# A change to a kernel

A Trainium2 kernel in raw Bass. Each change is traced through the code before it is run; then its result is given, and at the end why.

## The inputs

The reference program's inputs, by name, type and shape:

~~~text
x: float32 [4096, 128]
adj: float32 [4096, 4096]
L0_gnn_d_list: float32 [3, 4096]
L0_gnn_weight: float32 [128, 128]
L0_gnn_filt: float32 [3, 4096]
L0_gnn_bias: float32 [128]
L1_gnn_t: float32 [1]
L1_gnn_alpha: float32 [1]
L1_gnn_W: float32 [128, 128]
L1_gnn_b: float32 [128]
L2_gnn_W1: float32 [128, 128]
L2_gnn_b1: float32 [128]
L2_gnn_W2: float32 [128, 128]
L2_gnn_b2: float32 [128]
L3_gnn_W: float32 [128, 256]
L3_gnn_b: float32 [128]
~~~

## The kernel

This version passes the check below. Parts that the changes do not touch are left out, as marked.

~~~python
from contextlib import ExitStack
import concourse.bass as bass
from concourse import mybir
F32 = mybir.dt.float32
F16 = mybir.dt.float16
BF16 = mybir.dt.bfloat16
U32 = mybir.dt.uint32
ALU = mybir.AluOpType
ACT = mybir.ActivationFunctionType
AXX = mybir.AxisListType.X
# ... lines 11 to 17 stand in the diff
ROW_PIECES = 2
X_PARTS = 4
TOP = 4
WIDE = 4
WIDE5 = 6
REGION_TILES = 5
TILE_SLOTS = 8
LATE_ORDER = [4, 3, 2, 0, 1]
# ... lines 26 to 39 stand in the diff
OPERAND = [0, 1, 0, 1, 1, 0]
def gnn_kernel(nc, x, adj, d_list, w0, filt, bias0, alpha, w1, b1, wz, bz, w2, b2, w3, b3, out):
    N, D = x.shape
    JD = d_list.shape[0]
    KT = N // P
# ... lines 45 to 52 stand in the diff
    x_dram[0] = x
    y_dram = nc.dram_tensor("y_scratch", [N, D], F32).ap()
    part_dram = nc.dram_tensor("part_scratch", [NCH, P, CHUNK], F32).ap()
    with ExitStack() as ctx:
        def sb(name, shape, dt):
            return ctx.enter_context(nc.sbuf_tensor(name, shape, dt))
        def ps(name, shape, dt=F32):
            return ctx.enter_context(nc.psum_tensor(name, shape, dt))
        def sem(name):
            return ctx.enter_context(nc.semaphore(name))
        kept = sb("kept", [P, NCH, KEPT, 2, CHUNK], F16)
        slot_elems = UNIT * 2 * CHUNK
        nat_elems = TPC * CHUNK * 2
        region = sb("region", [P, 4 * nat_elems + 2 * slot_elems], F16)
        ring = [region[:, s * slot_elems:(s + 1) * slot_elems].rearrange("p (k h n) -> p k h n", k=UNIT, h=2)
                for s in range(UPC)]
# ... lines 69 to 71 left out
        stage = [s.rearrange("p (k h n) -> p k h n", k=UNIT, h=2) for s in stage_flat]
        region_elems = 4 * nat_elems + 2 * slot_elems
        near_end = UPC * slot_elems
# ... lines 75 to 93 left out
        xin = sb("xin", [P, TPC, D], F32)
# ... lines 95 to 116 left out
        rs_part = [sb(f"rs_part{b}", [P, NAT_UNITS, TPC], F32) for b in range(2)]
# ... lines 118 to 135 left out
        S = bias[3][:, :].rearrange("p (t r) -> p t r", r=TOP)
# ... lines 137 to 151 left out
        def late_acc(p, c):
            if p == 4:
                return wide[c] if c < WIDE else pt[c % 2][:, :]
            return wide5[c] if c < len(wide5) else wide[c - len(wide5)]
# ... lines 156 to 160 left out
        rows_summed_act, rows_summed_dve = sem("rows_summed_act"), sem("rows_summed_dve")
        tr_done, high_done, low_done = sem("tr_done"), sem("high_done"), sem("low_done")
        stage_used = sem("stage_used")
        stage_stored = [[sem(f"stage_stored{s}_{part}") for part in range(len(STORES))] for s in range(2)]
        unit_loaded = [sem(f"unit_loaded{s}") for s in range(UPC)]
        unit_used = sem("unit_used")
        acc_full, hT_ready, nat_full, nat_read = sem("acc_full"), sem("hT_ready"), sem("nat_full"), sem("nat_read")
        xT_full, xT_ready, zT_read = sem("xT_full"), sem("xT_ready"), sem("zT_read")
        xin_loaded, xin_free = sem("xin_loaded"), sem("xin_free")
        var_ready, std_ready, yop_ready = sem("var_ready"), sem("std_ready"), sem("yop_ready")
# ... lines 171 to 177 left out
        near_full, near_copied, near_used = sem("near_full"), sem("near_copied"), sem("near_used")
# ... lines 179 to 181 left out
        y_stored = [sem(f"y_stored{b}") for b in range(2)]
        tile_loaded = [sem(f"tile_loaded{s}") for s in range(TILE_SLOTS)]
        tile_used = sem("tile_used")
        late_loaded_unit = [sem(f"late_loaded_unit{s}") for s in range(UPC)]
        late_used = sem("late_used")
        res_loaded = sem("res_loaded")
        gath_used, x3_used = sem("gath_used"), sem("x3_used")
        x3_loaded = [sem(f"x3_loaded{t}") for t in range(X3_BUFFERS)]
        gath_loaded = [sem(f"gath_loaded{t}") for t in range(TPC)]
        def nth(passes, p, c):
            return passes.index(p) * NCH + c + 1
        ALL = [0, 1, 2, 3, 4, 5]
        XT = [2, 3, 4, 5]
        XTS = [2, 4, 5]
        XIN = [1, 2, 4, 5]
        XINL = [1, 2]
# ... lines 198 to 220 stand in the diff
            for c in range(unrolled):
                body(c, c % 2, c // 2)
            with eng.Fori(unrolled // 2, NCH // 2) as pair:
                body(pair * 2, 0, pair)
                body(pair * 2 + 1, 1, pair)
        def first(c):
            return isinstance(c, int) and c == 0
        def rows(t, c):
            return t[bass.ds(c * CHUNK, CHUNK), :].rearrange("(t p) f -> p t f", p=P)
        def per_row(v, c):
            return v[:, bass.ds(c * TPC, TPC)].unsqueeze(2).to_broadcast([P, TPC, D])
# ... lines 232 to 242 left out
        def _(sp):
            def load_natural(c, par, m):
                for u in range(NAT_UNITS):
                    s = u % 4
                    if not (isinstance(c, int) and c == 0 and u < 4):
                        before = c * NAT_UNITS + (u - 4) + 1
                        sp.wait_ge(tr_done, before * TPC)
                        sp.nop(nofuse=True)
                        sp.wait_ge(rows_summed_dve, before * ROW_PIECES)
                        sp.nop(nofuse=True)
                        sp.wait_ge(rows_summed_act, before * ROW_PIECES)
                    sp.dma_start(nat[s], adj[bass.ds(c * CHUNK, CHUNK), u * CHUNK:(u + 1) * CHUNK]
                                 .rearrange("(t p) k -> p t k", p=P)).then_inc(nat_loaded[s], 16)
                    if first(c) and u < X_PARTS:
                        q = slice(u * XT_PART, (u + 1) * XT_PART)
                        sp.dma_start(x0[:, q, :], x.rearrange("(t p) f -> p t f", p=P)[:, q, :]
                                     ).then_inc(x0_loaded[u], 16)
            each_chunk(sp, load_natural)
            def early_slot(u):
                done = (NCH - 1) * NAT_UNITS + min(6 + u, NAT_UNITS)
                sp.wait_ge(tr_done, done * TPC)
# ... lines 264 to 272 stand in the diff
                        sp.wait_ge(stage_stored[s][part], 16 * units)
            for k, (c, u, k0) in enumerate(UNITS1):
                if c == 0:
# ... lines 276 to 296 stand in the diff
                each_chunk(sp, units)
            stream(2)
            stream(3)
            sp.wait_ge(acc_full, 4 * NCH)
            def load_late(k):
                p, c, u = LATE[k]
                slot = LATE_SLOTS[k]
                if slot in LATE_SLOTS[:k]:
# ... lines 305 to 314 stand in the diff
                        sp.wait_ge(tile_used, n - TILE_SLOTS + 1)
# ... lines 316 to 330 stand in the diff
            pool.memset(ident[:, :], 0.0).then_inc(ident_made, 1)
            pool.memset(ones3[:, :], 0.0).then_inc(ident_made, 1)
            pool.memset(eps_ln[:, :], 1e-5).then_inc(consts, 1)
            pool.memset(eps_d2[:, :], 1e-10).then_inc(consts, 1)
            pool.memset(gath_all[:, :, :, :], 0.0).then_inc(consts, 1)
            pool.wait_ge(ident_made, 2)
            pool.memset(ones3[0:3, :], 1.0).then_inc(consts, 1)
            pool.affine_select(out=ident[:, :], in_=ident[:, :], compare_op=ALU.not_equal, fill=1.0, base=0,
                               pattern=[[-1, P]], channel_multiplier=1).then_inc(ident_made, 1)
            for dst, src in PARAM_LOADS[1::2]:
                pool.dma_start(dst, src).then_inc(par_loaded[1], 16)
            def store_units(c, par, m):
# ... lines 343 to 349 stand in the diff
                                       stage_flat[s][:, cols]).then_inc(stage_stored[s][part], 16)
            each_chunk(pool, store_units)
            def load_xin(p, source, c, first):
                if not first:
                    pool.wait_ge(xin_free, nth(XIN, p, c) - 1)
                pool.nop(nofuse=True)
                pool.dma_start(xin[:, :, :], rows(source, c)).then_inc(xin_loaded, 16)
            def residual_pass(p, source):
                if p > 1:
                    pool.wait_ge(xout_stored, 16 * nth(XIN, p, -1))
                each_chunk(pool, lambda c, par, m: load_xin(p, source, c, p == 1 and isinstance(c, int) and c == 0))
            for c in range(NCH):
                if c == 2:
                    pool.wait_ge(part_stored, 16 * (NCH - 2))
                if c > 2:
                    pool.wait_ge(hT_ready, nth(ALL, 1, c - 1))
                if c >= 2:
                    pool.dma_start(xT[:, :], part_dram[c, :, :]).then_inc(part_loaded, 16)
                load_xin(1, x_dram[0], c, c == 0)
            residual_pass(2, x_dram[1])
            pool.wait_ge(xout_stored, 16 * nth(XIN, 2, NCH - 1))
            for dst, src in [(w2_sb[:, :], w2), (bias[4][:, :], b2.partition_broadcast(P)),
                             (bias[5][:, :], b3.partition_broadcast(P))]:
                pool.dma_start(dst, src).then_inc(late_loaded, 16)
            def load_x2(g):
                pool.dma_start(x2_in[g % 2], rows(x_dram[2], g)).then_inc(x2_loaded[g % 2], 16)
            pool.wait_ge(acc_full, 4 * NCH)
# ... lines 377 to 383 left out
            def distances(g_tiles, g):
                pool.wait_ge(near_used, (g + 1) * TPC)
# ... lines 386 to 402 left out
            def low_y(g_tiles, g):
                pool.wait_ge(yhi_ready, g + 1)
                pool.wait_ge(xT_full, nth(XT, 4, g))
# ... lines 406 to 410 left out
                nc.gpsimd.tensor_tensor(yop[1][:, 1, g_tiles, :], x2, yop[1][:, 0, g_tiles, :], ALU.subtract
                                        ).then_inc(yop_ready, 1)
            for g in range(NCH):
# ... lines 414 to 416 left out
                pool.dma_start(rows(y_dram, g), yw[g % 2]).then_inc(y_stored[g % 2], 16)
                if g + 2 < NCH:
                    pool.wait_ge(yop_ready, nth(YOP, "y", g))
                    pool.wait_ge(xT_full, nth(XT, 4, g))
# ... lines 421 to 425 left out
            pool.wait_ge(near_used, KT)
            for b in range(2):
                pool.wait_ge(y_stored[b], 16 * NCH // 2)
            for c in range(NCH):
                for t in range(TPC):
                    if c > 0:
                        pool.wait_ge(gath_used, (c - 1) * TPC + t + 1)
                    if c > 0 or t >= 2:
                        before = c * TPC + t - 2
                        pool.wait_ge(gath_loaded[before % TPC], 16 * TOP * (before // TPC + 1))
                    for r in range(TOP):
                        pool.indirect_dma_start(gath[t][:, r, :], None, y_dram,
                                                bass.IndirectOffsetOnAxis(ap=idx8(c * TPC + t)[:, r:r + 1], axis=0)
# ... lines 439 to 445 left out
        def act_epilogue(act, p, c, par):
            n = nth(ALL, p, c)
            if p in (2, 5):
                act.wait_ge(xT_full, nth(XT, p, c))
                if not (p == 2 and isinstance(c, int) and c == 0):
# ... lines 451 to 455 left out
            if p in (0, 3, 4, 5) or (p == 1 and isinstance(c, int) and c < 2):
                act.wait_ge(acc_full, n)
                if not (p == 0 and isinstance(c, int) and c == 0):
                    act.wait_ge(nat_full, n - 1)
                nc.scalar.activation(hT[:, :], late_acc(p, c) if p >= 4 else acc[par][:, :], ACT.Copy,
# ... lines 461 to 466 left out
            target = {1: x_dram[1], 2: x_dram[2], 4: x_dram[3], 5: out}[p]
            act.wait_ge(xout_ready, nth(XIN, p, c))
            act.nop(nofuse=True)
            act.dma_start(rows(target, c), xout[:, :, :]).then_inc(xout_stored, 16)
        @block.scalar
        def _(act):
            for dst, src in PARAM_LOADS[::2]:
                act.dma_start(dst, src).then_inc(par_loaded[0], 16)
            act.wait_ge(consts, 3)
            def split_high(c, par, m):
# ... lines 477 to 496 stand in the diff
                        n = c * NAT_UNITS * ROW_PIECES + u * ROW_PIECES + t // 2
                        if t == 1:
                            act.wait_ge(nat_loaded[u % 4], 16 * (c * 2 + u // 4 + 1))
                        if kt == 1 and not (isinstance(c, int) and c < 2):
                            act.wait_ge(rows_closed, c - 1)
                        if not (first(c) and u == 0):
                            act.wait_ge(rows_summed_act, n - 1)
                        discard = (xin, xout)[t // 2][:, :, :].rearrange("p t f -> p (t f)").bitcast(BF16)
                        nc.scalar.activation(discard[:, 0:CHUNK], nat[u % 4][:, t, :], ACT.Copy,
                                             accum_out=rs_part[par][:, u, t:t + 1]).then_inc(rows_summed_act, 1)
                    if kt == 7 and not first(c):
                        act_epilogue(act, 0, c - 1, 1 - par)
                    if kt == KT - 2 and not (isinstance(c, int) and c < 2):
                        act.wait_ge(part_full, c - 1)
                        if not isinstance(c, int) or c > 2:
# ... lines 512 to 515 left out
                        act.dma_start(part_dram[bass.ds(c, 1), :, :].rearrange("c p n -> (c p) n"), xT[:, :]
# ... lines 517 to 523 left out
            def copy_squares(c, par):
                act.wait_ge(sqT_full, c + 1)
                nc.scalar.activation(sqT[0:3, bass.ds(c * CHUNK, CHUNK)], sq_bank(par), ACT.Copy).then_inc(sqT_ready, 1)
# ... lines 527 to 555 left out
            def turned_x2(g):
                act.wait_ge(xT_full, nth(XT, 4, g))
# ... lines 558 to 568 left out
            def scale_yw(g):
                act.wait_ge(yw_full, g + 1)
                if g >= 2:
                    act.wait_ge(y_stored[g % 2], 16 * (g // 2))
# ... lines 573 to 577 left out
            for i in range(KT + TPC + 1):
                if 0 < i < KT:
                    if i >= 2:
                        act.wait_ge(near_used, i - 1)
                    copy_near(i, range(NCH))
                g, step_of = divmod(i - TPC - 1, TPC)
                if g >= 0:
# ... lines 585 to 587 left out
                    elif step_of == 1:
                        degrees(g)
                    elif step_of == 2:
# ... lines 591 to 604 left out
        def _(dve):
# ... lines 606 to 612 left out
            def counted(kind, c, body):
                if isinstance(c, int) and c == 0:
# ... lines 615 to 617 left out
                before = count[0]
                body()
                if isinstance(c, int) and c == 0:
                    steps_of[kind] = count[0] - before
            def close(kind, chunks=NCH):
                count[0] = start_of[kind] + chunks * steps_of[kind]
            def split(p, src, c):
                buf = yop[OPERAND[p + 1]]
                hi, lo = buf[:, 0, bass.ds(c * TPC, TPC), :], buf[:, 1, bass.ds(c * TPC, TPC), :]
                step(nc.vector.tensor_scalar(hi, src, Y_SCALE[p], None, ALU.mult))
                nc.vector.scalar_tensor_tensor(lo, src, Y_SCALE[p], hi, ALU.mult, ALU.subtract).then_inc(yop_ready, 1)
            def layernorm(p, c):
# ... lines 630 to 638 left out
                if not (p == 1 and isinstance(c, int) and c == 0):
# ... lines 640 to 650 left out
            def residual(c):
                dve.wait_ge(nat_full, nth(ALL, 4, c))
                for t in range(TPC):
                    half, within = divmod(t, TPC // 2)
                    held = res_rows(half, c, 1)[:, 0, within, :]
# ... lines 656 to 664 left out
            def close_mix(c):
                dve.wait_ge(gath_used, (c + 1) * TPC)
                dve.wait_ge(nat_read, nth(ALL, 4, c))
# ... lines 668 to 674 left out
            def epilogue(p, c, par):
                n = nth(ALL, p, c)
                if p == 2:
                    dve.wait_ge(xT_ready, nth(XTS, p, c))
                    dve.wait_ge(acc_full, n)
# ... lines 680 to 682 left out
                if p == 1 and not (isinstance(c, int) and c < 2):
                    dve.wait_ge(part_loaded, 16 * (c - 1))
                    dve.wait_ge(acc_full, n)
# ... lines 686 to 713 left out
                if p == 3:
                    if isinstance(c, int) and c == 0:
                        dve.wait_ge(xout_stored, 16 * nth(XIN, 2, NCH - 1))
                    else:
                        dve.wait_ge(xT_full, nth(XT, 3, c) - 1)
# ... lines 719 to 722 left out
                    step(nc.vector.tensor_reduce(sq[:, bass.ds(c * TPC, TPC)], xin[:, :, :], AXX, ALU.add))
                    if not (isinstance(c, int) and c < 2):
                        dve.wait_ge(sqT_full, c - 1)
                    step(nc.vector.tensor_scalar(sq_rest[:, 0:TPC], sq[:, bass.ds(c * TPC, TPC)],
# ... lines 727 to 733 left out
                    dve.wait_ge(xT_full, nth(XT, 3, c))
                    zh = zT[:, 0, bass.ds(c * CHUNK, CHUNK)]
                    step(nc.vector.tensor_scalar(zh, pxT[:, :], Z_SCALE, None, ALU.mult))
                    nc.vector.scalar_tensor_tensor(zT[:, 1, bass.ds(c * CHUNK, CHUNK)], pxT[:, :], Z_SCALE, zh,
# ... lines 738 to 743 left out
                elif p != LAST:
# ... lines 745 to 764 left out
                nc.vector.tensor_reduce(scale[:, :], setup_rows.rearrange("p (j t) -> p t j", j=JD), AXX,
                                        ALU.add).then_inc(setup_dve, 1)
                dve.wait_ge(setup_dve, SETUP_DVE)
            y0_part(0)
            def scale_projected(c):
                dve.wait_ge(nat_full, nth(ALL, 0, c))
                nc.vector.tensor_tensor(t_nat[:, :, :], pnat[:, :, :], per_row(scale, c), ALU.mult).then_inc(nat_read, 1)
            def split_projected(c):
                dve.wait_ge(nat_read, nth(ALL, 0, c))
                split(0, t_nat[:, :, :], c)
            def split_low(c, par, m):
# ... lines 776 to 787 stand in the diff
                        y0_part((4, 11, 18).index(kt) + 1)
                    if first(c) and kt == 7:
                        setup_products()
                    if first(c) and kt == 24:
                        setup_copies()
                    if kt % 2 == 0:
                        u, t = divmod(kt, TPC)
                        if t == 0:
                            dve.wait_ge(nat_loaded[u % 4], 16 * (c * 2 + u // 4 + 1))
                        nc.vector.tensor_reduce(rs_part[par][:, u, t:t + 1], nat[u % 4][:, t, :],
                                                AXX, ALU.add).then_inc(rows_summed_dve, 1)
                    if kt == 14 and not first(c):
                        scale_projected(c - 1)
                    if kt == 15 and not first(c):
                        counted(0, c - 1, lambda: split_projected(c - 1))
                dve.wait_ge(rows_summed_dve, (c + 1) * NAT_UNITS * ROW_PIECES)
                dve.wait_ge(rows_summed_act, (c + 1) * NAT_UNITS * ROW_PIECES)
                nc.vector.tensor_reduce(rs[:, bass.ds(c * TPC, TPC)], rs_part[par][:, :, :].rearrange("p u t -> p t u"),
# ... lines 806 to 827 left out
            def search(i):
                dve.wait_ge(near_copied, (i + 1) * NCH)
                step(nc.vector.max(top8[:, i, :], near[i % 2]))
                nc.vector.max_index(idx8(i), top8[:, i, :], near[i % 2]).then_inc(near_used, 1)
# ... lines 832 to 837 left out
            for i in range(KT + TPC - 1):
                if i < KT:
                    search(i)
                g, step_of = divmod(i - TPC + 1, TPC)
# ... lines 842 to 845 left out
            for c in range(NCH):
                for t in range(TPC + 1):
                    if (c, t) == (0, 1):
                        residual_bias()
                    for ahead in RESIDUAL_AT.get((c, t), []):
# ... lines 851 to 856 left out
        def pe_turn(pe, p, c, x3=None):
# ... lines 858 to 860 left out
            elif p == 4:
# ... lines 862 to 875 left out
            elif not first(c):
# ... lines 877 to 880 left out
            elif p == 3:
                pe.wait_ge(xT_ready, nth(XTS, 2, NCH - 1))
            elif p == 5:
# ... lines 884 to 888 left out
            last.then_inc(xT_full, 1)
        def pe_project(pe, p, c):
            n = nth(ALL, p, c)
            pe.wait_ge(hT_ready, n)
            if p == 5:
                pe.wait_ge(xT_ready, nth(XTS, 5, c))
            if not (p == 0 and first(c)):
                pe.wait_ge(nat_read, n - 1)
            into = late_nat if p >= 4 else pnat[:, :, :]
            for t in range(TPC):
                h = hT[:, t * P:(t + 1) * P]
                if p == 1:
                    last = nc.tensor.transpose(into[:, t, :], h, ident[:, :])
                elif p == 5:
                    nc.tensor.matmul(into[:, t, :], xT[:, t * P:(t + 1) * P], wT[:, 1, :], start=True, stop=False)
                    last = nc.tensor.matmul(into[:, t, :], h, wT[:, 2, :], start=False, stop=True)
                else:
                    w = {0: w0_sb[:, :], 2: wT[:, 0, :], 3: wz_sb[:, :], 4: w2_sb[:, :]}[p]
                    last = nc.tensor.matmul(into[:, t, :], h, w, start=True, stop=True)
            last.then_inc(nat_full, 1)
# ... lines 909 to 913 left out
        def pe_squares(pe, c, par):
            pe.wait_ge(sq_ready, c + 1)
            if not (isinstance(c, int) and c < 2):
                pe.wait_ge(sqT_ready, c - 1)
            for t in range(TPC):
                last = nc.tensor.transpose(sq_bank(par)[:, t * P:(t + 1) * P], sq_parts[par][:, t, :], ident16)
            last.then_inc(sqT_full, 1)
        TURN_AT = {2: 2, 3: 20}
        PROJECT_AT = {0: 11, 1: 4, 2: 10, 3: 3}
        SQUARES_AT = 26
        def pe_epilogue_at(pe, kt, p, c):
            if TURN_AT.get(p) == kt:
# ... lines 926 to 936 stand in the diff
            rows_j = JD * KT
            def setup_transposes():
                for loaded in par_loaded:
                    pe.wait_ge(loaded, 16 * PARAMS // 2)
                for k in range(3):
                    last = nc.tensor.transpose(pxT[:, k * D:(k + 1) * D], t_nat[:, k, :], ident[:, :])
                last.then_inc(setup_pe, 1)
# ... lines 944 to 953 stand in the diff
                if kt < early_tiles(c):
                    if kt % TPC == 0:
                        pe.wait_ge(yop_ready, nth(YOP, 0, kt // TPC))
                    if kt == 0 and c > 2:
                        pe.wait_ge(part_ready, c - 2)
                    yh, yl = (yop[OPERAND[1]][:, h, kt, :] for h in range(2))
                    final = kt == early_tiles(c) - 1
                    nc.tensor.matmul(pxT[:, :], yh, hi, start=(kt == 0), stop=False)
                    nc.tensor.matmul(pxT[:, :], yh, lo, start=False, stop=False)
                    early = nc.tensor.matmul(pxT[:, :], yl, hi, start=False, stop=final)
                    if final:
                        early.then_inc(part_full, 1)
                if first(c) and kt % XT_PART == 0:
                    pe.wait_ge(y0_ready, kt // XT_PART + 1)
                if kt == 0 and not (isinstance(c, int) and c < 2):
                    pe.wait_ge(hT_ready, c - 1)
                yh, yl = (yop[OPERAND[0]][:, h, kt, :] for h in range(2))
                nc.tensor.matmul(acc[par][:, :], yh, hi, start=(kt == 0), stop=False)
                between(1)
                nc.tensor.matmul(acc[par][:, :], yh, lo, start=False, stop=False)
                between(2)
# ... lines 975 to 981 stand in the diff
                    u = kt // TPC
                    if kt % TPC == 0:
                        pe.wait_ge(nat_loaded[u % 4], 16 * (c * 2 + u // 4 + 1))
                    if not (first(c) and kt < 4):
                        pe.wait_ge(low_done, c * KT + kt - 3)
                    def turn(t):
                        ins = nc.tensor.transpose(pt[kt % 4][:, t * P:(t + 1) * P],
                                                  nat[u % 4][:, t, (kt % TPC) * P:(kt % TPC + 1) * P],
                                                  ident[:, :])
                        if t == TPC - 1:
# ... lines 992 to 995 left out
                    elif not first(c):
# ... lines 997 to 1001 left out
                    if first(c) and kt == 20:
                        setup_transposes()
                    if not first(c):
                        pe_epilogue_at(pe, kt, 0, c - 1)
                if first(c):
# ... lines 1007 to 1009 left out
            for kt in range(KT - LAG, KT):
                products_of(NCH - 1, 1, kt, lambda t: None)
            def product_pass(p, before):
                source = p - 1
                def chunk(c, par, m):
                    n = nth(ALL, p, c)
                    pe.wait_ge(hT_ready, n - 2)
                    for kt in range(KT):
                        if p == 1 and kt < early_tiles(c):
                            continue
# ... lines 1020 to 1038 stand in the diff
                            if p == 3 and kt == SQUARES_AT:
                                pe_squares(pe, c - 1, 1 - par)
                        else:
                            pe_epilogue_at(pe, kt, before, NCH - 1)
                if p == 1:
                    for c in range(NCH):
                        chunk(c, c % 2, c // 2)
                else:
                    each_chunk(pe, chunk)
            product_pass(1, 0)
            product_pass(2, 1)
            product_pass(3, 2)
            def closeness(i, columns):
                zh, zl = (zT[:, h, i * P:(i + 1) * P] for h in range(2))
                for j in columns:
                    n = i * NCH + j
                    cols = slice(j * CHUNK, (j + 1) * CHUNK)
                    into = pt[n % NEAR_BANKS][:, :]
                    if n >= NEAR_BANKS:
                        pe.wait_ge(near_copied, n - NEAR_BANKS + 1)
                    nc.tensor.matmul(into, zh, zT[:, 0, cols], start=True, stop=False)
                    nc.tensor.matmul(into, zh, zT[:, 1, cols], start=False, stop=False)
                    nc.tensor.matmul(into, zl, zT[:, 0, cols], start=False, stop=False)
                    nc.tensor.matmul(into, ones3[:, :], sqT[:, cols], start=False, stop=True).then_inc(near_full, 1)
            pe.wait_ge(zT_read, NCH - 1)
            pe.wait_ge(sqT_ready, NCH - 1)
            closeness(0, range(1))
            pe_project(pe, 3, NCH - 1)
            closeness(0, range(1, 3))
            pe_turn(pe, 3, NCH - 1)
            closeness(0, range(3, 5))
            pe_squares(pe, NCH - 1, 1)
            closeness(0, range(5, NCH - 1))
            pe.wait_ge(sqT_ready, NCH)
            pe.wait_ge(zT_read, NCH)
            pe.wait_ge(late_loaded, 16 * LATE_PARAMS)
            closeness(0, range(NCH - 1, NCH))
# ... lines 1076 to 1091 stand in the diff
                    closeness(i, range(NCH))
                g, step_of = divmod(i - TPC - 1, TPC)
                if g >= 0 and step_of == 0:
                    pe_turn(pe, 4, g)
                if g >= 0 and step_of == 1:
                    pe_project_x2(pe, g)
                if i in WIDE_AT:
                    wide_products(WIDE_AT[i])
            for n, kt in enumerate(WIDE_REST):
                wide_products(kt)
                if n == 0:
# ... lines 1103 to 1129 stand in the diff
                last.then_inc(acc_full, 1)
            def bank_left(c):
                if c < len(wide5):
                    return nth(ALL, 4, c if c < WIDE else c + NCH - len(wide5))
                return nth(ALL, 5, c - len(wide5))
            def kept_column(kt):
                pe.wait_ge(yop_ready, nth(YOP, 4, kt // TPC))
# ... lines 1137 to 1159 stand in the diff
                    pe_turn(pe, 5, c + 1, ((c + 1) % X3_BUFFERS, (c + 1) // X3_BUFFERS + 1))
            for c in range(WIDE5, NCH):
                for kt in range(KT):
                    if kt == 0:
                        pe.wait_ge(hT_ready, bank_left(c))
                    last = chunk_columns(5, c, [kt])
                    if (c, kt) in FINISH_AT:
                        finish_chunk(FINISH_AT[c, kt])
                last.then_inc(acc_full, 1)
            pe_project(pe, 5, NCH - 1)
LATE_PARAMS = 3
# ... lines 1171 to 1187 left out
~~~

## The check

Each version is built for the chip and then run in the instruction-level simulator with its race detector on. The run must end, and the outputs must be finite and agree with the reference within bounds. A version can fail by a data race, a semaphore race, a deadlock, NaN or inf, wrong values, a read of memory that it has not written, or a refusal by the build. The simulator fills memory that was never written with NaN and refuses most reads of bytes that still belong to an earlier tile.

## Change 1, to the kernel above

~~~diff
--- before.py
+++ after.py
@@ -11,7 +11,8 @@
 P = 128
 CHUNK = 512
 TPC = CHUNK // P
-KEPT = 7
+KEPT_LOW = 3
+KEPT_HIGH = 4
 UNIT = 5
 STORES = [(0, 3), (3, 5)]
 LAG = 4
@@ -26,14 +27,16 @@
 NEAR_BANKS = 3
 LAST = 5
 X3_BUFFERS = 3
-WIDE_AT = {8: 0, 9: 1, 11: 2, 12: 7, 14: 3, **{i: i - 8 for i in range(16, 32)}}
+WIDE_AT = {i: i - 8 for i in range(8, 32)}
 FIRST_NEAR = 5
 SUMS_AHEAD = 4
 FINISH_AT = {(6, 0): 0, (6, 9): 1, (6, 18): 2, (6, 27): 3, (7, 4): 4, (7, 13): 5, (7, 22): 6}
 RESIDUAL_AT = {(0, 2): [0], (0, 3): [1], (0, 4): [2], (1, 1): [3], **{(c, 3): [c + 3] for c in range(1, 5)}}
-PROJECT4_AT = {(4, 6): 1, (4, 15): 2, (4, 26): 3, (5, 12): 4, (6, 12): 5, (7, 12): 6}
-WIDE_REST = [4, 5, 6, 24, 25, 26, 27, 28, 29, 30, 31]
-LATE_AT = {25: 0, 27: 1, 29: 2}
+PROJECT4_AT = {(4, 14): 1, (4, 21): 2, (4, 28): 3, (5, 12): 4, (6, 12): 5, (7, 12): 6}
+WIDE_REST = [24, 25, 26, 27]
+LATE_AT = {24: [0], 27: [1, 2]}
+LATE_EARLY = 3
+FIRST_LATE = 10
 A_SCALE = 64.0
 Z_SCALE = 16.0
 Y_SCALE = {-1: 256.0, 0: 16.0, 1: 128.0, 2: 512.0, 3: 512.0, 4: 128.0}
@@ -45,8 +48,16 @@
     NCH = N // CHUNK
     NAT_UNITS = KT // TPC
     XT_PART = KT // X_PARTS
+    KEPT = KEPT_LOW + KEPT_HIGH
     UPC = (KT - KEPT) // UNIT
     assert D == P and UPC * UNIT + KEPT == KT and NCH % 2 == 0
+    LAST_STREAMED = KT - KEPT_HIGH - 1
+    def is_kept(kt):
+        return kt < KEPT_LOW or kt > LAST_STREAMED
+    def kept_place(kt):
+        return kt if kt < KEPT_LOW else kt - (KT - KEPT)
+    def place(kt):
+        return divmod(kt - KEPT_LOW, UNIT)
     at_dram = nc.dram_tensor("at_scratch", [NCH, UPC, P, UNIT * 2 * CHUNK], F16).ap()
     x_dram = [None, nc.dram_tensor("x1_scratch", [N, D], F32).ap(), nc.dram_tensor("x2_scratch", [N, D], F32).ap(),
               nc.dram_tensor("x3_scratch", [N, D], F32).ap()]
@@ -198,23 +209,16 @@
         YOP = [0, 1, 2, "y", 4]
         def early_tiles(c):
             return max(0, (c - 1) * TPC)
-        UNITS1 = [(c, u, max(0, early_tiles(c) - KEPT - u * UNIT)) for c in range(NCH) for u in range(UPC)
-                  if KEPT + (u + 1) * UNIT > early_tiles(c)]
+        UNITS1 = [(c, u, max(0, early_tiles(c) - KEPT_LOW - u * UNIT)) for c in range(NCH) for u in range(UPC)
+                  if KEPT_LOW + (u + 1) * UNIT > early_tiles(c)]
         def units1(u):
             return [unit for unit in UNITS1 if unit[1] == u]
-        def used1(k):
-            return sum(1 for unit in UNITS1[:k + 1] if unit[1] < UPC - 1)
         LATE = ([(4, c, u) for c in range(WIDE, NCH) for u in range(UPC)]
                 + [(5, c, u) for u in range(UPC) for c in range(WIDE5)]
                 + [(5, c, u) for c in range(WIDE5, NCH) for u in range(UPC)])
         LATE_SLOTS = [LATE_ORDER[k % UPC] for k in range(len(LATE))]
-        def ends_chunk(k):
-            p, c, u = LATE[k]
-            return u == UPC - 1 and not (p == 5 and c < WIDE5)
         def late_released(k):
-            if ends_chunk(k):
-                return acc_full, nth(ALL, *LATE[k][:2])
-            return late_used, sum(1 for before in range(k + 1) if not ends_chunk(before))
+            return late_used, k + 1
         def late_loads(k):
             return LATE_SLOTS[:k + 1].count(LATE_SLOTS[k])
         def each_chunk(eng, body, unrolled=2):
@@ -264,9 +268,9 @@
                 sp.wait_ge(rows_summed_dve, done * ROW_PIECES)
                 sp.wait_ge(rows_summed_act, done * ROW_PIECES)
                 if u == UPC - 2:
-                    sp.wait_ge(stage_used, NCH * (UPC - 1))
+                    sp.wait_ge(stage_used, NCH * UPC - 1)
                 if u == UPC - 1:
-                    sp.wait_ge(acc_full, NCH)
+                    sp.wait_ge(stage_used, NCH * UPC)
                 for s in range(2):
                     units = NCH * UPC // 2 if u >= UPC - 2 + s else (UPC + 1 - s) // 2
                     for part in range(len(STORES)):
@@ -276,21 +280,16 @@
                     early_slot(u)
                 else:
                     before = max(b for b in range(k) if UNITS1[b][1] == u)
-                    if u == UPC - 1:
-                        sp.wait_ge(acc_full, nth(ALL, 1, UNITS1[before][0]))
-                    else:
-                        sp.wait_ge(unit_used, used1(before))
+                    sp.wait_ge(unit_used, before + 1)
                 sp.dma_start(ring[u][:, k0:, :, :].rearrange("p k h n -> p (k h n)"),
                              at_dram[c, u, :, k0 * 2 * CHUNK:]).then_inc(unit_loaded[u], 16)
             def stream(p):
                 def units(c, par, m):
                     for u in range(UPC):
-                        if u == UPC - 1:
-                            sp.wait_ge(acc_full, p * NCH + c)
-                        elif p == 2 and first(c):
-                            sp.wait_ge(unit_used, used1(UNITS1.index(units1(u)[-1])))
+                        if p == 2 and first(c):
+                            sp.wait_ge(unit_used, UNITS1.index(units1(u)[-1]) + 1)
                         else:
-                            sp.wait_ge(unit_used, used1(len(UNITS1)) + ((p - 2) * NCH + c - 1) * (UPC - 1) + u + 1)
+                            sp.wait_ge(unit_used, ((p - 2) * NCH + c - 1) * UPC + (len(UNITS1) + u + 1))
                         sp.dma_start(ring[u].rearrange("p k h n -> p (k h n)"),
                                      at_dram[bass.ds(c, 1), u, :, :].rearrange("c p n -> (c p) n")
                                      ).then_inc(unit_loaded[u], 16)
@@ -305,10 +304,10 @@
                     sp.wait_ge(*late_released(max(b for b in range(k) if LATE_SLOTS[b] == slot)))
                 sp.dma_start(ring[slot].rearrange("p k h n -> p (k h n)"), at_dram[c, u, :, :]
                              ).then_inc(late_loaded_unit[slot], 16)
-            for kt in range(KEPT, KT):
-                u, k = divmod(kt - KEPT, UNIT)
+            for kt in range(KEPT_LOW, LAST_STREAMED + 1):
+                u, k = place(kt)
                 for c in range(WIDE):
-                    n = (kt - KEPT) * WIDE + c
+                    n = (kt - KEPT_LOW) * WIDE + c
                     if n == REGION_TILES:
                         sp.wait_ge(zT_read, NCH)
                     if n >= TILE_SLOTS:
@@ -316,15 +315,17 @@
                     sp.dma_start(tiles[n % TILE_SLOTS].rearrange("p h n -> p (h n)"),
                                  at_dram[c, u, :, k * 2 * CHUNK:(k + 1) * 2 * CHUNK]
                                  ).then_inc(tile_loaded[n % TILE_SLOTS], 16)
-                if kt in LATE_AT:
-                    sp.wait_ge(near_used, KT - 1 if LATE_AT[kt] == 0 else KT)
-                    load_late(LATE_AT[kt])
-            sp.wait_ge(acc_full, nth(ALL, 4, WIDE - 1))
-            sp.wait_ge(yop_ready, nth(YOP, "y", NCH - 1))
-            sp.wait_ge(xT_full, nth(XT, 4, NCH - 1))
-            for b in range(2):
-                sp.wait_ge(y_stored[b], 16 * NCH // 2)
-            for k in range(len(LATE_AT), len(LATE)):
+                for k in LATE_AT.get(kt, []):
+                    sp.wait_ge(near_used, KT - 1 if k == 0 else KT)
+                    load_late(k)
+            for k in range(LATE_EARLY, len(LATE)):
+                if k == LATE_EARLY:
+                    sp.wait_ge(tile_used, (KT - KEPT) * WIDE)
+                if k == LATE_EARLY + 1:
+                    sp.wait_ge(yop_ready, nth(YOP, "y", NCH - 1))
+                    sp.wait_ge(xT_full, nth(XT, 4, NCH - 1))
+                    for b in range(2):
+                        sp.wait_ge(y_stored[b], 16 * NCH // 2)
                 load_late(k)
         @block.gpsimd
         def _(pool):
@@ -343,7 +344,7 @@
                 for u in range(UPC):
                     s = (par * UPC + u) % 2
                     for part, (k0, k1) in enumerate(STORES):
-                        pool.wait_ge(low_done, c * KT + KEPT + u * UNIT + k1)
+                        pool.wait_ge(low_done, c * KT + u * UNIT + (KEPT_LOW + k1))
                         pool.nop(nofuse=True)
                         cols = slice(k0 * 2 * CHUNK, k1 * 2 * CHUNK)
                         pool.dma_start(at_dram[bass.ds(c, 1), u, :, cols].rearrange("c p n -> (c p) n"),
@@ -477,20 +478,18 @@
                 for kt in range(KT):
                     g = c * KT + kt
                     act.wait_ge(tr_done, g + 1)
-                    if kt < KEPT:
-                        dst = kept[:, bass.ds(c, 1), kt, 0, :].rearrange("p c n -> p (c n)")
+                    if is_kept(kt):
+                        dst = kept[:, bass.ds(c, 1), kept_place(kt), 0, :].rearrange("p c n -> p (c n)")
                     else:
-                        u = (kt - KEPT) // UNIT
+                        u, within = place(kt)
                         s = (par * UPC + u) % 2
-                        if (kt - KEPT) % UNIT == 0 and not (isinstance(c, int) and c * UPC + u < 2):
-                            if u == 1:
-                                act.wait_ge(acc_full, c)
-                            else:
-                                act.wait_ge(stage_used, c * (UPC - 1) + u - 1 if u > 1 else c * (UPC - 1))
-                        for part, (k0, k1) in enumerate(STORES):
-                            if (kt - KEPT) % UNIT == k0 and not (isinstance(c, int) and c * UPC + u < 2):
-                                act.wait_ge(stage_stored[s][part], 16 * (m * UPC + (par * UPC + u) // 2))
-                        dst = stage[s][:, (kt - KEPT) % UNIT, 0, :]
+                        if not (isinstance(c, int) and c * UPC + u < 2):
+                            if within == 0:
+                                act.wait_ge(stage_used, c * UPC + u - 1)
+                            for part, (k0, k1) in enumerate(STORES):
+                                if within == k0:
+                                    act.wait_ge(stage_stored[s][part], 16 * (m * UPC + (par * UPC + u) // 2))
+                        dst = stage[s][:, within, 0, :]
                     nc.scalar.activation(dst, pt[kt % 4][:, :], ACT.Copy, scale=A_SCALE).then_inc(high_done, 1)
                     if kt % 2 == 1:
                         u, t = divmod(kt, TPC)
@@ -776,12 +775,11 @@
                 for kt in range(KT):
                     g = c * KT + kt
                     dve.wait_ge(high_done, g + 1)
-                    if kt < KEPT:
-                        hi = kept[:, bass.ds(c, 1), kt, 0, :].rearrange("p c n -> p (c n)")
-                        lo = kept[:, bass.ds(c, 1), kt, 1, :].rearrange("p c n -> p (c n)")
+                    if is_kept(kt):
+                        hi, lo = (kept[:, bass.ds(c, 1), kept_place(kt), h, :].rearrange("p c n -> p (c n)") for h in range(2))
                     else:
-                        s = (par * UPC + (kt - KEPT) // UNIT) % 2
-                        hi, lo = (stage[s][:, (kt - KEPT) % UNIT, h, :] for h in range(2))
+                        u, within = place(kt)
+                        hi, lo = (stage[(par * UPC + u) % 2][:, within, h, :] for h in range(2))
                     nc.vector.scalar_tensor_tensor(lo, pt[kt % 4][:, :], A_SCALE, hi, ALU.mult,
                                                    ALU.subtract).then_inc(low_done, 1)
                     if first(c) and kt in (4, 11, 18):
@@ -926,11 +924,11 @@
                 pe_turn(pe, p, c)
             if PROJECT_AT[p] == kt:
                 pe_project(pe, p, c)
-        def products(p, into, kt, high, low, first_tile=0, last_tile=KT - 1):
+        def products(p, into, kt, high, low, first_tile=0):
             y = yop[OPERAND[p]]
             nc.tensor.matmul(into, y[:, 0, kt, :], high, start=(kt == first_tile), stop=False)
             nc.tensor.matmul(into, y[:, 0, kt, :], low, start=False, stop=False)
-            return nc.tensor.matmul(into, y[:, 1, kt, :], high, start=False, stop=(kt == last_tile))
+            return nc.tensor.matmul(into, y[:, 1, kt, :], high, start=False, stop=(kt == KT - 1))
         @block.tensor
         def _(pe):
             pe.wait_ge(ident_made, 3)
@@ -944,10 +942,10 @@
                 pe.wait_ge(setup_dve, 3)
                 nc.tensor.transpose(setup_rows, hT[0:rows_j, 0:P], ident[0:rows_j, 0:rows_j]).then_inc(setup_pe, 1)
             def stored(c, par, kt):
-                if kt < KEPT:
-                    return [kept[:, bass.ds(c, 1), kt, h, :].rearrange("p c n -> p (c n)") for h in range(2)]
-                s = (par * UPC + (kt - KEPT) // UNIT) % 2
-                return [stage[s][:, (kt - KEPT) % UNIT, h, :] for h in range(2)]
+                if is_kept(kt):
+                    return [kept[:, bass.ds(c, 1), kept_place(kt), h, :].rearrange("p c n -> p (c n)") for h in range(2)]
+                u, within = place(kt)
+                return [stage[(par * UPC + u) % 2][:, within, h, :] for h in range(2)]
             def products_of(c, par, kt, between):
                 hi, lo = stored(c, par, kt)
                 pe.wait_ge(low_done, c * KT + kt + 1)
@@ -975,7 +973,7 @@
                 last = nc.tensor.matmul(acc[par][:, :], yl, hi, start=False, stop=(kt == KT - 1))
                 if kt == KT - 1:
                     last.then_inc(acc_full, 1)
-                elif kt >= KEPT and (kt - KEPT) % UNIT == UNIT - 1:
+                elif not is_kept(kt) and place(kt)[1] == UNIT - 1:
                     last.then_inc(stage_used, 1)
             def transposing_chunk(c, par, m):
                 for kt in range(KT):
@@ -1020,19 +1018,20 @@
                         start = early_tiles(c) if p == 1 else 0
                         if first(c) and kt % TPC == 0:
                             pe.wait_ge(yop_ready, nth(YOP, source, kt // TPC))
-                        if kt < KEPT:
-                            hi, lo = (kept[:, bass.ds(c, 1), kt, h, :].rearrange("p c n -> p (c n)") for h in range(2))
+                        if is_kept(kt):
+                            hi, lo = (kept[:, bass.ds(c, 1), kept_place(kt), h, :].rearrange("p c n -> p (c n)")
+                                      for h in range(2))
                         else:
-                            u = (kt - KEPT) // UNIT
-                            if p == 1 and (c, u, (kt - KEPT) % UNIT) in UNITS1:
-                                pe.wait_ge(unit_loaded[u], 16 * (units1(u).index((c, u, (kt - KEPT) % UNIT)) + 1))
-                            if p > 1 and (kt - KEPT) % UNIT == 0:
+                            u, within = place(kt)
+                            if p == 1 and (c, u, within) in UNITS1:
+                                pe.wait_ge(unit_loaded[u], 16 * (units1(u).index((c, u, within)) + 1))
+                            if p > 1 and within == 0:
                                 pe.wait_ge(unit_loaded[u], 16 * (len(units1(u)) + (p - 2) * NCH + c + 1))
-                            hi, lo = (ring[u][:, (kt - KEPT) % UNIT, h, :] for h in range(2))
+                            hi, lo = (ring[u][:, within, h, :] for h in range(2))
                         last = products(p, acc[par][:, :], kt, hi, lo, start)
                         if kt == KT - 1:
                             last.then_inc(acc_full, 1)
-                        elif kt >= KEPT and (kt - KEPT) % UNIT == UNIT - 1:
+                        elif not is_kept(kt) and within == UNIT - 1:
                             last.then_inc(unit_used, 1)
                         if not first(c):
                             pe_epilogue_at(pe, kt - start, p, c - 1)
@@ -1076,16 +1075,16 @@
             def wide_products(kt):
                 pe.wait_ge(yop_ready, nth(YOP, "y", kt // TPC))
                 for c in range(WIDE):
-                    if kt < KEPT:
-                        hi, lo = (kept[:, c, kt, h, :] for h in range(2))
+                    if is_kept(kt):
+                        hi, lo = (kept[:, c, kept_place(kt), h, :] for h in range(2))
                     else:
-                        n = (kt - KEPT) * WIDE + c
+                        n = (kt - KEPT_LOW) * WIDE + c
                         pe.wait_ge(tile_loaded[n % TILE_SLOTS], 16 * (n // TILE_SLOTS + 1))
                         hi, lo = (tiles[n % TILE_SLOTS][:, h, :] for h in range(2))
                     last = products(4, late_acc(4, c), kt, hi, lo)
                     if kt == KT - 1:
                         last.then_inc(acc_full, 1)
-                    elif kt >= KEPT:
+                    elif not is_kept(kt):
                         last.then_inc(tile_used, 1)
             for i in range(KT):
                 if i > 0:
@@ -1103,27 +1102,30 @@
                     pe_turn(pe, 4, NCH - 1)
                 if n == 1:
                     pe_project_x2(pe, NCH - 1)
-            pe_project(pe, 4, 0)
             pe.wait_ge(near_copied, KT * NCH)
-            def chunk_columns(p, c, kts, last_tile=KT - 1):
+            def chunk_columns(p, c, kts):
                 for kt in kts:
-                    if kt < KEPT:
-                        hi, lo = (kept[:, c, kt, h, :] for h in range(2))
+                    if is_kept(kt):
+                        hi, lo = (kept[:, c, kept_place(kt), h, :] for h in range(2))
                     else:
-                        u, within = divmod(kt - KEPT, UNIT)
+                        u, within = place(kt)
                         k = LATE.index((p, c, u))
                         slot = LATE_SLOTS[k]
                         if within == 0:
                             pe.wait_ge(late_loaded_unit[slot], 16 * late_loads(k))
                         hi, lo = (ring[slot][:, within, h, :] for h in range(2))
-                    last = products(p, late_acc(p, c), kt, hi, lo, 0, last_tile)
-                    if kt >= KEPT and within == UNIT - 1 and not ends_chunk(k):
+                    last = products(p, late_acc(p, c), kt, hi, lo)
+                    if not is_kept(kt) and within == UNIT - 1:
                         last.then_inc(late_used, 1)
                 return last
+            chunk_columns(4, WIDE, range(FIRST_LATE))
+            for kt in range(LAST_STREAMED + 1, KT):
+                wide_products(kt)
+            pe_project(pe, 4, 0)
             for c in range(WIDE, NCH):
                 if c - 2 >= WIDE:
                     pe.wait_ge(hT_ready, nth(ALL, 4, c - 2))
-                for kt in range(KT):
+                for kt in range(FIRST_LATE if c == WIDE else 0, KT):
                     last = chunk_columns(4, c, [kt])
                     if (c, kt) in PROJECT4_AT:
                         pe_project(pe, 4, PROJECT4_AT[c, kt])
@@ -1137,23 +1139,24 @@
                 for c in range(WIDE5):
                     if kt == 0:
                         pe.wait_ge(hT_ready, bank_left(c))
-                    last = chunk_columns(5, c, [kt], KEPT - 1)
-                return last
+                    last = chunk_columns(5, c, [kt])
+                    if kt == KT - 1:
+                        last.then_inc(acc_full, 1)
             def unit_columns(u, c):
-                kts = range(KEPT + u * UNIT, KEPT + (u + 1) * UNIT)
+                kts = range(KEPT_LOW + u * UNIT, KEPT_LOW + (u + 1) * UNIT)
                 pe.wait_ge(yop_ready, nth(YOP, 4, kts[-1] // TPC))
-                chunk_columns(5, c, kts, KEPT - 1)
-            KEPT5 = [[0], [1], [2], [3], [4, 5], [6]]
+                chunk_columns(5, c, kts)
             for u in range(UPC):
-                for kt in KEPT5[u]:
-                    kept_column(kt)
+                if u < KEPT_LOW:
+                    kept_column(u)
                 for c in range(WIDE5):
                     unit_columns(u, c)
                     if (u, c) == (0, 1):
                         pe_project(pe, 4, NCH - 1)
+            for kt in range(LAST_STREAMED + 1, KT - 1):
+                kept_column(kt)
             pe_turn(pe, 5, 0, (0, 1))
-            for c in range(WIDE5):
-                chunk_columns(5, c, KEPT5[UPC], KEPT - 1).then_inc(acc_full, 1)
+            kept_column(KT - 1)
             def finish_chunk(c):
                 pe_project(pe, 5, c)
                 if c + 1 < NCH:
~~~

### Trace

1. The hunks, in order.
 - Constants: `KEPT` splits into `KEPT_LOW = 3` and `KEPT_HIGH = 4`. `WIDE_AT`, `PROJECT4_AT`, `WIDE_REST` and `LATE_AT` change; `LATE_EARLY` and `FIRST_LATE` are new.
 - Helpers `is_kept`, `kept_place`, `place`.
 - `UNITS1` and `late_released` are re-based; `used1` and `ends_chunk` go.
 - SP: the waits of `early_slot`, pass 1, `stream`, the tile loads and the late loads.
 - Pool: the `low_done` threshold of the stores.
 - ACT and DVE: destination in `kept`/`stage`, and the `stage_used` wait.
 - PE: `products`, `stored`, `stage_used`/`unit_used`/`tile_used`/`late_used` increments, `chunk_columns(4, WIDE, range(FIRST_LATE))` moved ahead of the last wide tiles, and a new order in pass 5.

2. Shapes. `FINISH_AT` reaches chunk 7, and the tables fit N = 4096: NCH = 8, KT = 32, KEPT = 7, UPC = 5. `LAST_STREAMED` = 27. Kept tiles are 0..2 (places 0..2) and 28..31 (places 28-25 = 3 to 6). Streamed tiles are 3..27; unit u holds 3+5u..7+5u. `kept` still has seven places, so SBUF does not grow.

3. Staging. Global unit g = 5c+u uses slot g%2, so it must follow unit g-2, the (g-1)th release. `act.wait_ge(stage_used, c * UPC + u - 1)` gives g-1. Unit 4 formerly ended a chunk and signalled `acc_full`; now it ends at tile 27, and `elif not is_kept(kt) and place(kt)[1] == UNIT - 1` signals `stage_used`. At c=1, u=1, g=6: the wait is 5, unit 4 of chunk 0. With LAG 4 its product falls around step 31 of chunk 0, while ACT wants it at tile 8 of chunk 1. No cycle. The store wait 16*(5m + (5par+u)//2) equals 16*(g//2), the earlier stores of that slot. Pool's threshold c*32 + 3 + 5u + k1 counts exactly the tiles through k1. This closes.

4. Is a tile 28..31 read under the wrong name? ACT writes `kept_place(kt)` half 0, DVE half 1, and PE's `stored` reads the same index after `low_done` reaches c*KT+kt+1. `kept` is never rewritten, so the lagged products of 28..31 in the next chunk cannot be overtaken. `early_tiles(c)` takes `max` over c, which suggests c is a Python integer on PE there; the calling lines are left out.

5. `early_slot`. Region: nat is 4*4096 = 16384 elements, plus two slots of 5120. If stage follows nat (lines 69-71 are left out), ring 3 (15360..20480) meets stage 0, whose last unit is 38, release 39 = `NCH * UPC - 1`. Ring 4 (20480..25600) meets both, release 40 = `NCH * UPC`. The store counts of 20 per slot remain. PE reaches release 40 at tile 27 without SP. Closed under that layout.

6. Pass 1. `UNITS1` has 5,5,5,4,4,3,2,1 = 29 entries. Checks: c=7, early 24, only u=4, k0 = 24-23 = 1; PE starts at tile 24, `place` = (4,1), found. c=6, early 20: (3, 2), found. c=3, early 8: unit 0 ends at 8 and is excluded; tile 8 is (1,0), found. c=4: tile 12 is (1,4), and its release comes on that same tile. Each entry releases `unit_used` once, in list order, so `before + 1` is exact. Stream: p=2, c=1, u: 0+29+u+1; p=3, c=0: 7*5+29+u+1. Both name the same unit of the chunk before. Closed.

7. Wide tiles. Tile number n = (kt-3)*4+c, 0..99, matches on SP and PE, and `tile_used` reaches 100. `WIDE_AT` runs kt 0..23 at i = 8..31. The wait on y group g falls at i = 4g+8; `pe_turn` of group g+1 falls at i = 4g+9. The earlier table also needed group 1 at i=12 and group 2 at i=16, so inside the loop the group waits keep their places.

8. Can `WIDE_REST` lock? kt=24 waits for y group 6 before `pe_turn(pe, 4, 7)`; formerly that turn came first. ACT finishes group 6 at its i=29..32 and starts group 7 at i=33; DVE's group 6 ends at i=30 and group 7 starts at 31. Group 5 already meets this relation inside the loop (wait at i=28, next turn at i=29). The printed order shows no dependence of group 6 on turn 7.

9. SP in that stretch. After issuing tile 24 it waits `near_used` 31, which is DVE's search 30, fed by closeness already issued in PE's loop. Tiles 25..27 follow, then `near_used` 32 for k=1,2. Tile 99 needs `tile_used` 92, through kt=25. PE needs no late unit before kt=27 is done. No cycle.

10. `chunk_columns(4, WIDE, range(10))` reads kept 0..2, unit 0 (k=0, slot 4) and tiles 8,9 of unit 1 (k=1, slot 3); both are loaded under `LATE_AT`. It writes pt[0], whose last closeness reading is covered by `pe.wait_ge(near_copied, KT * NCH)`. Operand y groups 0..2 are covered by the group 6 wait of kt=24. The open accumulation in pt[0] is interleaved with wide tiles 28..31. The Trainium skill's PSUM page says a first matmul clears bits over its own bank only; these are continuing products into the four wide accumulators, and the in-between `pe_project(pe, 4, 0)` starts in `late_nat`. `late_nat` was already written during chunk 4, so it cannot be pt[0]. The group resumes at kt=10 with start false. Sound.

11. Slot 0 is the riskiest load: k=3 now waits only `tile_used` 100, and the x2/yw waits move to k=4 (slot 1). Does ring 0, elements 0..5120, hold x2_in or yw? The placing lines 75-93 are left out. `REGION_TILES = 5` tiles of 1024 are 5120, exactly slot 0; two x2_in and two yw of 1024 make 4096, filling 5120..9216 below two near buffers of 8192 ending at `near_end` = 25600. That sum fits the split of waits, and also k=0 needing only `near_used` 31. It is an inference, but nothing printed contradicts it. For k=4 the y, `xT_full` and `y_stored` waits depend on PE only through group 7, which needs no late unit.

12. `late_used`. PE's order is p4 chunks 4..7 by unit, then p5 by u then c<6, then chunks 6,7: the order of `LATE`. Every unit ends inside 3..27 with `within == UNIT - 1`, so `k + 1` is exact, and tile 31 carries only `acc_full`. Reuse at k=5, slot 4, waits 1. Closed.

13. Pass 4 projections. `(4, 14)`, `(4, 21)`, `(4, 28)` lie at or after kt 10, so none is skipped. Project 0 follows wide tile 31, whose four increments give `acc_full` 33..36. Chunk 6 waits hT 37; ACT needs project 3 at (4,28) and chunk 4 full. Reachable.

14. Pass 5 visits tiles 0, 3..7, 1, 8..12, 2, 13..27, 28..30, 31: start on 0, stop on 31, each once. Unit 0 waits operand group 1 only, ahead of `pe_project(pe, 4, NCH - 1)`; units 1..4 wait groups 3,4,5,6 and 28 waits 7, all after that projection. `kept_column(KT - 1)` raises `acc_full` for c = 0..5 in order, 41..46, after `pe_turn(pe, 5, 0, (0, 1))`. Chunks 6 and 7 then find every operand group ready.

15. Names: `within` is set wherever it is tested; no printed line keeps `used1`, `ends_chunk` or `last_tile`.

16. Forecast: no fault is shown. The riskiest access is the late load into slot 0, closed by `sp.wait_ge(tile_used, (KT - KEPT) * WIDE)` given the size sum of step 11. The remaining doubt is a race there should the hidden layout differ. A pass is expected.

Verdict before the run: it passes the check (chance of passing: 83 in 100).

### Result

The version failed with a data race.

~~~text
RaceCondition: Single-core race (core 0)
WRITE(xin) without proper synchronization with prior op WRITE(xin) that updates xin_loaded to 16, but this WRITE only waited on xin_loaded >= 0. The prior op is SDMA packets on SWDGE queue 0 (qPoolDynamic) engines 0,1,2,3,4,5,6,7,8,9,10,11,12,13,14,15 (#85 on engine 0).
Prior Instruction I-1319 :  PL DMACopy out=[dt.float32@xin_set:[[512, 128], [128, 4], [1, 128]]] in=[dt.float32@in_x_set:[[128, 128], [16384, 4], [1, 128]]] queue=qPoolDynamic mode=Copy oob_is_err=True cce_op=AluOpType.bypass single_packet=False ant_dge_precooked=False  update:S[xin_loaded]+=16
Current Instruction I-3175 : ACT Activation wait:S[rows_summed_act]>=R[Activation_tmp_3172] out=[dt.bfloat16@xin_set:[[1024, 128], [1, 512]], dt.float32@rs_part1_set+29:[[32, 128], [1, 1]]] in=[dt.float32@region_set+6656:[[13312, 128], [1, 512]], 0, 1, 0] func=ActivationFunctionType.Copy  update:S[rows_summed_act]++1
~~~

## Trying a fix

Both writes touch `xin`. The prior one is Pool's first `load_xin`, from `in_x_set`; the current one is ACT's discarded row-sum output: `rs_part1_set+29` is u=7, t=1, so kt=29 of chunk 7. That load has `first` true and waits for nothing itself. It was ordered only by Pool's last store, whose `low_done` threshold was 7*32 + 7 + 20 + 5 = 256, past tile 31. With `KEPT_LOW + k1` it is 252, tile 27, so the load can overtake the ACT write two tiles later. The new threshold is right for the store. The load needs its own edge: `rows_summed_act` at 8*8*2 = 128, the count `early_slot` already uses, names the writer directly. Elsewhere, DVE waits for both final row counts, and the first `xT` reload waits on `part_stored`.

~~~diff
--- before.py
+++ after.py
@@ -354,4 +354,6 @@
                 if not first:
                     pool.wait_ge(xin_free, nth(XIN, p, c) - 1)
+                else:
+                    pool.wait_ge(rows_summed_act, NCH * NAT_UNITS * ROW_PIECES)
                 pool.nop(nofuse=True)
                 pool.dma_start(xin[:, :, :], rows(source, c)).then_inc(xin_loaded, 16)
~~~

The first load now follows all 128 ACT row sums, so no discarded output can meet it in `xin`; later loads keep `xin_free`. ACT reaches 128 without anything from this load, and all Pool stores are issued before the wait, so no cycle appears. The count is the one SP and DVE already wait for. The remaining risk is a second fault hidden behind this early one, chiefly the late load into ring slot 0, whose layout lines are left out. Chance of passing: 82 in 100.

The patched version passed the check.

The run confirms the missing edge and shows no second fault in the simulator; the patched version was not run on a chip. The patch cures the fault and keeps the whole change. The last `xin` discard is the 127th row sum, so 128 also waits for one discard into `xout`. The load into `xin` does not need that one, and the patch takes back nothing else of the change. No other printed place needs mending.

## Why change 1 failed

The rule is that a load by one queue into a buffer that another engine uses as scrap must be ordered against each scrap write to it, by a wait or a chain of waits. The scrap writes that come before the load in the kernel's plan must be finished when it starts. `discard = (xin, xout)[t // 2]` makes ACT such a writer.

Before the change, 256 on `low_done` needed `high_done` for tile 31, which ACT issues after the `kt` 29 discard on a queue the Trainium skill's TensorE page calls strict FIFO.

A chip can be harmed: if the discard lands after the load, the first 256 floats per partition of x chunk 0 become scrap. The skill's architecture page calls such unsynchronised access a real hazard; which order timing gives is not run.

The trace in hindsight. Step 3 went wrong. It found that "Pool's threshold c*32 + 3 + 5u + k1 counts exactly the tiles through k1" and closed on the stores alone, without setting its last value beside the old one. Step 2 had already put the last streamed tile at 27, so the missing four tiles were in hand.

No step visited what Pool does next: `load_xin(1, x_dram[0], c, c == 0)`, where `if not first:` removes the only wait. Nor did any step list the other writers of `xin`, though the `discard` line is printed.

Step 16 was wrong that no fault is shown and that a pass is expected, and it placed the remaining doubt in the wrong buffer. It ranked slot 0 of the late ring as the riskiest access; the message reports nothing there, and the patched version passed with that load as it was. The unit counts recounted from steps 3, 6 and 9 (29 entries in `UNITS1`, `tile_used` 92 for tile 99) hold.

To carry over. When a change lowers a value that a queue waits for, the last one included, compare the old and new thresholds and check which later instruction on that queue, here a DMA into a buffer another engine uses as scrap, relied on the old one.
